# A change to a kernel

A Trainium2 kernel in raw Bass. Each change is traced through the code before it is run; then its result is given, and at the end why.

## The inputs

From the reference program:

~~~python
kernel_name = 'mk_adaln_d1_jaxref_r4_9c84b6'
~~~

The reference program's inputs, by name, type and shape:

~~~text
L0_attn_X: float32 [4, 512, 512]
L0_attn_W_in: float32 [1536, 512]
L0_attn_b_in: float32 [1536]
L0_attn_W_out: float32 [512, 512]
L0_attn_b_out: float32 [512]
L0_ffn_gate_w: float32 [64, 512]
L0_ffn_gu_w: float32 [64, 256, 512]
L0_ffn_dp_w: float32 [64, 512, 128]
L0_ffn_sh_gate_w: float32 [128, 512]
L0_ffn_sh_up_w: float32 [128, 512]
L0_ffn_sh_down_w: float32 [512, 128]
L0_ffn_sh_gate1_w: float32 [1, 512]
L0_c: float32 [4, 512]
L0_wmod: float32 [512, 3072]
~~~

## The kernel

This version passes the check below. Parts that the changes do not touch are left out, as marked.

~~~python
from contextlib import ExitStack
import numpy as np
import concourse.bass as bass
from concourse import mybir
ALU = mybir.AluOpType
ACT = mybir.ActivationFunctionType
F32 = mybir.dt.float32
BF16 = mybir.dt.bfloat16
I32 = mybir.dt.int32
U32 = mybir.dt.uint32
P = 128
BATCH = 4
SEQ = 512
D = 512
KC = D // P
TPB = SEQ // P
TOKENS = BATCH * SEQ
TILES = TOKENS // P
ROT = D // 2
HALF = ROT // 2
EXPERTS = 64
TOPK = 8
# ... lines 23 to 26 left out
WSLOTS = 4
SLOT_COLS = TOKENS // P
PAIRS = TOKENS * TOPK
XW = D + EXPERTS
EXPERT_TILES = TOKENS * TOPK // P + EXPERTS
PLAN = EXPERT_TILES + 8
ROUND = 8
AHEAD = 7
YBUFS = 4
ROUNDS = EXPERT_TILES // ROUND
assert AHEAD <= ROUND == PLAN - EXPERT_TILES
DUMMY_COL = EV * SLOT_COLS
BACK = 5
EARLY = 2
LATE = TOPK - EARLY
# ... lines 42 to 49 left out
    def __init__(self, sem, start=0):
        self.sem, self.start, self.n = sem, start, 0
# ... lines 52 to 55 left out
def build(nc, x_in, w_in, b_col, b_row, w_out, b_out, gates, experts, c_t, w_mod, tables, rope_rows,
# ... lines 57 to 63 left out
    with ctx:
        def sb(name, shape, dt=F32):
            return ctx.enter_context(nc.sbuf_tensor(name, shape, dt))
        def sem(name):
            return ctx.enter_context(nc.semaphore(name))
        x = sb("x", [P, TILES * D])
# ... lines 70 to 104 left out
        pair = sb("pair", [P, TILES, TOPK], I32)
# ... lines 106 to 112 left out
        mean_var = sb("mean_var", [P, TILES, 2])
        rstd = sb("rstd", [P, TILES])
        shift = sb("shift", [P, TILES])
        std = sb("std", [P, TILES])
# ... lines 117 to 126 left out
        topv = sb("topv", [P, TPB, TOPK])
# ... lines 128 to 137 left out
        gate_sh = sb("gate_sh", [P, TILES])
# ... lines 139 to 141 left out
        ktop = sb("ktop", [P, TILES, TOPK])
        spot = sb("spot", [P, TPB, TOPK], I32)
        spot_p = sb("spot_p", [P, TPB, TOPK], I32)
        spot_c = sb("spot_c", [P, TPB, TOPK], I32)
        place = [sb(f"place{i}", [P, TPB, TOPK], I32) for i in range(2)]
# ... lines 147 to 154 left out
        plan_f = sb("plan_f", [1, 2, PLAN])
        plan = sb("plan", [1, 2, PLAN], I32)
        cum_i = sb("cum_i", [1, EV], I32)
        rounds_f = sb("rounds_f", [1, 1])
        rounds_i = sb("rounds_i", [1, 1], I32)
        xg = [front[:, i * XW:(i + 1) * XW] for i in range(ROUND)]
        gid = sb("gid", [P, ROUND], I32)
        sid = sb("sid", [P, ROUND], I32)
        wgt = sb("wgt", [P, ROUND])
        xT = [h2T[:, i, :].rearrange("p (k t) -> p k t", k=KC) for i in range(4)]
        act, inter, iT = ([region[5][:, (2 * j + i) * P:(2 * j + i + 1) * P] for i in range(2)] for j in range(3))
        yb = [region[4][:, i * D:(i + 1) * D] for i in range(YBUFS)]
        back_at = [((0, 1, 2), (9, 10, 11)), ((3, 4, 5), (12, 13, 14)), ((6, 7, 8), (23, 24, 25)),
                   ((16, 17, 18), (26, 27, 28)), ((20, 21, 22), (29, 30, 31))]
        back_half = [[(wqkv if h[0] >= 20 else front)[:, (h[0] % 20) * D:(h[0] % 20 + LATE // 2) * D]
                      .rearrange("p (k d) -> p k d", k=LATE // 2) for h in halves] for halves in back_at]
        back = [[half[:, k, :] for half in halves for k in range(LATE // 2)] for halves in back_half]
        early = ([wo[:, i, :] for i in range(4)] + [xn[:, i, :] for i in range(4)] + [h2[:, i, :] for i in range(4)]
                 + [rows_a[:, i, :] for i in range(3)] + [rows_b[:, i, :] for i in range(2)] + [bias_kv[:, i, :] for i in range(2)]
                 + [r[:, 2 * i:2 * i + 2, :].rearrange("p a c -> p (a c)") for r in (kcos, ksin) for i in range(2)]
                 + [qcos[:, :], qsin[:, :], shared_act[:, :], shared_inter[:, :]]
                 + [shared_w[:, i * D:(i + 1) * D] for i in range(3)] + [region[5][:, i * D:(i + 1) * D] for i in (2, 3)])
        early = [early[k * TILES:(k + 1) * TILES] for k in range(EARLY)]
        assert all(len(e) == TILES for e in early)
        modr = [h2[0:BATCH, 0:3, :], h2T[0:BATCH, 0:3, :]]
        bout_r = h2[0:BATCH, 3, :]
        first = [h2T[0:BATCH, 3, :], shared_inter[0:BATCH, :]]
        mod_t = [shared_w[0:BATCH, i * D:(i + 1) * D] for i in range(3)]
        bank = [ctx.enter_context(nc.psum_tensor(f"bank{i}", [P, 512], F32)) for i in range(8)]
        mod_bank = [bank[m][0:BATCH, :] for m in (0, 1, 4, 6, 7, 0)]
        s_const = sem("s_const")
        s_cT = sem("s_cT")
        s_small = sem("s_small")
        s_wmod_part = [sem(f"s_wmod0_{k}") for k in range(KC)]
        s_wmod = [sem(f"s_wmod{i}") for i in range(NMOD)]
        s_x0 = sem("s_x0")
        s_x1 = sem("s_x1")
        s_xrest = sem("s_xrest")
        s_win = [sem("s_win_q"), sem("s_win_k"), sem("s_win_v")]
        s_att = sem("s_att")
        s_late = sem("s_late")
        s_modw = sem("s_modw")
        s_rows_a = sem("s_rows_a")
        s_rows_b = sem("s_rows_b")
        s_rows_g = sem("s_rows_g")
        s_prefill = sem("s_prefill")
        s_h2w = sem("s_h2w")
        s_kept = sem("s_kept")
        s_again = sem("s_again")
        s_scat = [sem("s_scat0"), sem("s_scat1")]
        s_tbl = [sem(f"s_tbl{i}") for i in range(4)]
        s_fill = sem("s_fill")
        s_silu = sem("s_silu")
        s_mod = sem("s_mod")
        s_modv = sem("s_modv")
        s_modT = sem("s_modT")
        s_modr = sem("s_modr")
        s_first = sem("s_first")
        s_cst = sem("s_cst")
        s_v = sem("s_v")
        s_vl = sem("s_vl")
        s_va = sem("s_va")
        s_vb = sem("s_vb")
        s_vq = sem("s_vq")
        s_vc = sem("s_vc")
        s_vd = sem("s_vd")
        s_mv = sem("s_mv")
        s_xn = sem("s_xn")
        s_pres = sem("s_pres")
        s_res = sem("s_res")
        s_tpA = sem("s_tpA")
        s_hT = sem("s_hT")
        s_kv = sem("s_kv")
        s_kvr = sem("s_kvr")
        s_kro = sem("s_kro")
        s_ksq = sem("s_ksq")
        s_kvp = sem("s_kvp")
        s_rn = sem("s_rn")
        s_q = sem("s_q")
        s_qT = sem("s_qT")
        s_qro = sem("s_qro")
        s_as = sem("s_as")
        s_ar = sem("s_ar")
        s_arow = sem("s_arow")
        s_woa = sem("s_woa")
        s_o = sem("s_o")
        s_or = sem("s_or")
        s_mv2 = sem("s_mv2")
        s_xn2 = sem("s_xn2")
        s_h2m = sem("s_h2m")
        s_shw = sem("s_shw")
        s_shg = sem("s_shg")
        s_shs = sem("s_shs")
        s_shi = sem("s_shi")
        s_shd = sem("s_shd")
        s_sht = sem("s_sht")
        s_shx = sem("s_shx")
        s_h2 = sem("s_h2")
        s_tpC = sem("s_tpC")
        s_h2T = sem("s_h2T")
# ... lines 255 to 274 left out
        s_gid = sem("s_gid")
# ... lines 276 to 296 left out
        x_tiles = x[:, :].rearrange("p (g d) -> p g d", g=TILES)
        h2_view = h2_rows[:, 0:D].rearrange("(b i p) d -> b p i d", i=TPB, p=P)
        w_view = h2_rows[:, D:XW].rearrange("(b i p) e -> b p i e", i=TPB, p=P)
        y_view = y_rows[:, :].rearrange("(g p k) d -> g p k d", p=P, k=TOPK)
# ... lines 301 to 307 left out
        LAST = BATCH - 1
        KEPT, HELD = 1, 2
        h2T_of = {0: h2T, KEPT: hT, HELD: h2T, LAST: xn}
        gate_banks = {0: 2, KEPT: 2, HELD: 4, LAST: 0}
        down_banks = {0: (2, 3, 2, 3), KEPT: (2, 3, 6, 7), HELD: (4, 5, 2, 3), LAST: (0, 1, 6, 7)}
        act_of = {0: shared_act[:, :], KEPT: shared_act[:, :], HELD: kv[:, 0, :], LAST: kv[:, 1, :]}
        inter_of = {0: shared_inter[:, :], KEPT: shared_inter[:, :], HELD: kv[:, 2, :], LAST: kv[:, 3, :]}
# ... lines 315 to 326 left out
        def _(sp):
# ... lines 328 to 351 left out
            def load_rows_b(b):
                for m in range(2):
                    sp.dma_start(rows_b[:, m, :], mod_row(3 + m, b)).then_inc(s_rows_b, 16)
            def store_rows(half):
                sp.wait_ge(s_modr, half + 1)
                sp.dma_start(mod_rows[:, :].rearrange("b (m d) -> b m d", m=NMOD)[:, 3 * half:3 * half + 3, :],
                             modr[half]).then_inc(s_modw, 16)
                sp.wait_ge(s_modw, 16 * (half + 1))
            store_rows(0)
            load_rows_a(0)
            sp.dma_start(x_tiles[:, TPB:2 * TPB, :], x_view[1]).then_inc(s_x1, 16)
            for m in range(3, NMOD):
                load_wmod(m)
            for b in range(2, BATCH):
                sp.dma_start(x_tiles[:, b * TPB:(b + 1) * TPB, :], x_view[b]).then_inc(s_xrest, 16)
            store_rows(1)
            load_rows_b(0)
            for b in range(BATCH):
                sp.dma_start(rows_g[:, b, :], mod_row(5, b)).then_inc(s_rows_g, 16)
            sp.dma_start(shared_w[:, :], experts[0]).then_inc(s_shw, 16)
            sp.wait_ge(s_fill, 3)
            sp.dma_start(slots[:, :].rearrange("(p c) w -> p (c w)", p=P), tbl[:, 0:EXPERTS * SLOT_COLS]).then_inc(s_prefill, 16)
            def next_rows_a(b):
                sp.wait_ge(s_woa, KC * b)
                sp.wait_ge(s_res, TPB * b)
                load_rows_a(b)
            next_rows_a(1)
            for b in range(BATCH):
                if b == KEPT:
                    sp.wait_ge(s_h2T, KC * (KEPT + 1))
                    sp.dma_start(h2t_kept[:, :], h2T[:, :, :].rearrange("p c s -> p (c s)")).then_inc(s_kept, 16)
                if b == LAST:
                    sp.wait_ge(s_q, KC * BATCH)
                    sp.wait_ge(s_kept, 16)
                    sp.dma_start(hT.rearrange("p c s -> p (c s)"), h2t_kept[:, :]).then_inc(s_again, 16)
                if b + 2 < BATCH:
                    next_rows_a(b + 2)
                sp.wait_ge(s_h2, TPB * (b + 1))
                sp.dma_start(h2_view[b], h2[:, :, :]).then_inc(s_h2w, 16)
                sp.wait_ge(s_wt, b + 1)
                sp.dma_start(w_view[b], wtok[:, :, :]).then_inc(s_ww, 16)
                if b + 1 < BATCH:
                    load_rows_b(b + 1)
            def load_w(e):
                slot = (e & (WSLOTS - 1)) * WROW
                sp.dma_start(wqkv[:, bass.ds(slot, WROW)], experts[bass.ds(e, 1)].rearrange("o p w -> (o p) w")).then_inc(s_w, 16)
            for e in range(1, WSLOTS + 1):
                if e > 1:
                    sp.wait_ge(s_w, 16 * (e - 1))
                load_w(e)
            for done in s_scat:
                sp.wait_ge(done, 16 * TOPK * TILES // 2)
            for i in range(4):
                n = EXPERTS * SLOT_COLS // 4
                sp.dma_start(tbl[:, SLOT_COLS + i * n:SLOT_COLS + (i + 1) * n],
                             slots[:, :].rearrange("(p c) w -> p (c w)", p=P)[:, i * n:(i + 1) * n]).then_inc(s_tbl[i], 16)
            sp.wait_ge(s_plan, 2)
            def next_w(e):
                done = sp.value_load(cum_i[0:1, bass.ds(e - WSLOTS, 1)], min_val=1, max_val=EXPERT_TILES)
                sp.wait_ge(s_d, done)
                apart(sp)
                sp.wait_ge(s_w, 16 * e - 16)
                apart(sp)
                load_w(e)
            def all_landed(e):
                tiles = sp.value_load(cum_i[0:1, e:e + 1], min_val=e, max_val=EXPERT_TILES)
                for j, landed in enumerate(s_sc):
                    sp.wait_ge(landed, ((tiles + (YBUFS - 1 - j)) >> (YBUFS.bit_length() - 1)) * 16)
                    apart(sp)
            def read_early(k, groups):
                all_landed(EXPERTS - (TOPK - 1 - k))
                for g in groups:
                    sp.dma_start(early[k][g], y_view[g, :, TOPK - 1 - k, :]).then_inc(s_early[k], 16)
            def read_back(g, h):
                sp.dma_start(back_half[g % BACK][h], y_view[g, :, h * LATE // 2:(h + 1) * LATE // 2, :]).then_inc(s_fl[g % BACK][h], 16)
            with sp.Fori(WSLOTS + 1, EXPERTS - 3) as e:
                next_w(e)
            for e in range(EXPERTS - 3, EV):
                next_w(e)
                n = e - (EXPERTS - 3)
                read_early(n // 2, range(TILES // 2 * (n % 2), TILES // 2 * (n % 2 + 1)))
            all_landed(EXPERTS - LATE // 2)
            for g in range(3):
                read_back(g, 1)
            for g in range(3, BACK):
                done = sp.value_load(cum_i[0:1, EXPERTS - BACK + g:EXPERTS - BACK + g + 1], min_val=1, max_val=EXPERT_TILES)
                sp.wait_ge(s_d, done)
                apart(sp)
                read_back(g, 1)
            sp.wait_ge(s_w, 16 * EXPERTS)
            used = rounds_used(sp)
            for landed in s_sc:
                sp.wait_ge(landed, used * (16 * ROUND // YBUFS))
            apart(sp)
            for g in range(BACK):
                read_back(g, 0)
            for g in range(TILES):
                sp.wait_ge(s_fo, g + 1)
                if g + BACK < TILES:
                    for h in range(2):
                        read_back(g + BACK, h)
                sp.dma_start(out_view[:, g:g + 1, :], x_tiles[:, g:g + 1, :]).then_inc(s_out, 16)
            sp.wait_ge(s_out, 16 * TILES)
        @block.gpsimd
        def _(pool):
            pool.iota(tbl[:, :], pattern=[[0, DUMMY_COL + 1]], base=PAIRS, channel_multiplier=0).then_inc(s_fill, 1)
            pool.iota(pair[:, :, :], pattern=[[P * TOPK, TILES], [1, TOPK]], base=0, channel_multiplier=TOPK).then_inc(s_fill, 1)
            pool.iota(first_row[:, :], pattern=[[TOKENS, EXPERTS]], base=0, channel_multiplier=0).then_inc(s_fill, 1)
            def scatter(b, first, last):
                pool.wait_ge(s_place, b + 1)
                for n in range(first, last):
                    i, k = n // TOPK, n % TOPK
                    if b == LAST and n == HT * TOPK:
                        pool.wait_ge(s_place, b + 2)
                    pool.indirect_dma_start(
                        out=slots[:, :], out_offset=bass.IndirectOffsetOnAxis(ap=place[b % 2][:, i, k:k + 1], axis=0),
                        in_=pair[:, b * TPB + i, k:k + 1], in_offset=None).then_inc(s_scat[b % 2], 16)
            def landed(b, n):
                pool.wait_ge(s_scat[b % 2], 16 * (TOPK * TPB * (b // 2) + n))
            pool.wait_ge(s_prefill, 16)
            pool.wait_ge(s_fill, 3)
            for b in range(BATCH - 1):
# ... lines 474 to 480 stand in the diff
            pool.wait_ge(s_ww, 16 * BATCH)
            pool.wait_ge(s_o, TPB * BATCH)
            pool.wait_ge(s_shg, KEPT + 1)
            def gather(t, s):
                if not (isinstance(t, int) and t < ROUND):
                    pool.wait_ge(s_T, t - ROUND + 1)
                    pool.wait_ge(s_wgt, t - ROUND + 1)
                apart(pool)
                pool.indirect_dma_start(
                    out=xg[s], out_offset=None, in_=h2_rows[:, :],
                    in_offset=bass.IndirectOffsetOnAxis(ap=gid[:, s:s + 1], axis=0),
                    bounds_check=TOKENS - 1, oob_is_err=False).then_inc(s_xg[s], 16)
            def put_rows(t, s):
                pool.wait_ge(s_sid, t + 1)
                pool.wait_ge(s_y, t + 1)
                apart(pool)
                pool.indirect_dma_start(
                    out=y_rows[:, :], out_offset=bass.IndirectOffsetOnAxis(ap=sid[:, s:s + 1], axis=0),
                    in_=yb[s % YBUFS], in_offset=None, bounds_check=PAIRS - 1,
                    oob_is_err=False).then_inc(s_sc[s % YBUFS], 16)
            for n in range(AHEAD):
                pool.wait_ge(s_gid, n + 1)
                gather(n, n)
            def round_pool(r):
                for s in range(ROUND):
                    n = s + AHEAD
                    pool.wait_ge(s_gid, r * ROUND + n + 1)
                    gather(r * ROUND + n, n % ROUND)
                    put_rows(r * ROUND + s, s)
            round_pool(0)
            used = rounds_used(pool)
            with pool.Fori(1, ROUNDS) as r:
                with pool.If(r < used):
                    round_pool(r)
            for n in range(AHEAD):
                pool.wait_ge(s_xg[n], used * 16 + 16)
        @block.scalar
        def _(sc):
            sc.wait_ge(s_cT, 16)
            sc.activation(silu_c[:, :], cT[:, :], ACT.Silu).then_inc(s_silu, 1)
            def norm1(b):
                sc.wait_ge(s_mv, b + 1)
                if b:
                    sc.wait_ge(s_tpA, KC * b)
                    sc.wait_ge(s_res, TPB * b)
                for i in range(TPB):
                    sc.activation(xn[:, i, :], x_at(b * TPB + i), ACT.Identity, bias=shift[:, b * TPB + i:b * TPB + i + 1],
                                  scale=rstd[:, b * TPB + i:b * TPB + i + 1]).then_inc(s_xn, 1)
            def turned_h(b, part=range(KC)):
                sc.wait_ge(s_modv, 1)
                if b:
                    sc.wait_ge(s_q, KC * b)
                for c in part:
                    sc.wait_ge(s_tpA, KC * b + c + 1)
                    at = c * BATCH + b
                    sc.activation(hT[:, c, :], bank[c % 2 if b else FIRST_TURN[c]][:, :], ACT.Identity, bias=firstc[:, at:at + 1],
                                  scale=firstc[:, KC * BATCH + at:KC * BATCH + at + 1]).then_inc(s_hT, 1)
            def key_norms(b, tiles=range(TPB)):
                for i in tiles:
                    sc.wait_ge(s_kro, TPB * b + i + 1)
                    if i == 0 and b:
                        sc.wait_ge(s_rn, b)
                    if i == 0 and b == 2:
                        sc.wait_ge(s_shi, 1)
                    if i or b:
                        sc.wait_ge(s_ksq, TPB * b + i)
                    sc.activation(square_junk, kb, ACT.Square, accum_out=ksq[:, i:i + 1]).then_inc(s_ksq, 1)
            def take_q(b, part=range(KC)):
                if b:
                    sc.wait_ge(s_o, TPB * b)
                else:
                    sc.wait_ge(s_small, 32)
                for c in part:
                    sc.wait_ge(s_q, KC * b + c + 1)
                    sc.activation(qT[:, c, :], bank[4 + c % 2][:, :], ACT.Identity,
                                  bias=bqc[:, c:c + 1]).then_inc(s_qT, 1)
            def norm2(b):
                if b:
                    sc.wait_ge(s_h2w, 16 * b)
                sc.wait_ge(s_mv2, b + 1)
                for i in range(TPB):
                    sc.activation(h2[:, i, :], x_at(b * TPB + i), ACT.Identity, bias=shift2[:, i:i + 1],
                                  scale=rstd2[:, i:i + 1]).then_inc(s_xn2, 1)
            def turned_h2(b, part=range(KC)):
                if b == HELD:
                    sc.wait_ge(s_kept, 16)
                elif b:
                    sc.wait_ge(s_shg, b)
                else:
                    sc.wait_ge(s_modw, 32)
                for c in part:
                    sc.wait_ge(s_tpC, KC * b + c + 1)
                    at = c * BATCH + b
                    sc.activation(h2T[:, c, :], bank[c % 2][:, :], ACT.Identity, scale=secondc[:, at:at + 1],
                                  bias=secondc[:, KC * BATCH + at:KC * BATCH + at + 1]).then_inc(s_h2T, 1)
            def norm2_half(b, j):
                if j == 0:
                    sc.wait_ge(s_h2w, 16 * b)
                sc.wait_ge(s_mv2, b + 1 + j)
                for i in range(HT * j, HT * j + HT):
                    sc.activation(h2[:, i, :], x_at(b * TPB + i), ACT.Identity, bias=shift2[:, i:i + 1],
                                  scale=rstd2[:, i:i + 1]).then_inc(s_xn2, 1)
            def turned_h2_half(b, j):
                sc.wait_ge(s_res, TPB * BATCH)
                for c in range(KC):
                    sc.wait_ge(s_tpC, KC * b + 2 * j + c // 2 + 1)
                    at = c * BATCH + b
                    sc.activation(xn[:, c, HT * P * j:HT * P * (j + 1)],
                                  bank[c // 2][:, HT * P * (c % 2):HT * P * (c % 2 + 1)], ACT.Identity,
                                  scale=secondc[:, at:at + 1],
                                  bias=secondc[:, KC * BATCH + at:KC * BATCH + at + 1]).then_inc(s_h2T, 1)
            def exponents(b):
                if b:
                    sc.wait_ge(s_wt, b)
                sc.wait_ge(s_top, b + 1)
                for i in range(TPB):
                    sc.activation(etop[:, i, :], logit[:, i, 1:EV], ACT.Exp, bias=ntop[:, i:i + 1]).then_inc(s_ex, 1)
                if b:
                    sc.wait_ge(s_gate, b)
                sc.activation(esh[:, :], logit[:, :, 0], ACT.Exp, scale=-1.0).then_inc(s_ex, 1)
            def shared_silu(b):
                sc.wait_ge(s_shg, b + 1)
                if b == KEPT:
                    sc.wait_ge(s_shi, 1)
                sc.wait_ge(s_ksq, TPB * (2 if b == 0 else BATCH))
                sc.activation(act_of[b], bank[gate_banks[b]][:, :], ACT.Silu).then_inc(s_shs, 1)
# ... lines 607 to 614 stand in the diff
                    norm2(b)
                    key_norms(b + 1, range(0, 1))
                    turned_h2(b, range(0, 2))
                    key_norms(b + 1, range(1, 2))
# ... lines 619 to 625 stand in the diff
                    norm2_half(b, 1)
# ... lines 627 to 633 stand in the diff
                if b + 2 < BATCH:
                    turned_h(b + 2, range(2, KC))
            for b in range(1, BATCH):
                shared_silu(b)
            def take_x(t, s):
                sc.wait_ge(s_T, t + 1)
                if not (isinstance(t, int) and t < 4):
                    sc.wait_ge(s_G, t - 3)
                sc.activation(h2T[:, s % 4, :], bank[s % 2][:, :], ACT.Copy).then_inc(s_xT, 1)
            def silu(t, s):
                sc.wait_ge(s_G, t + 1)
                if not (isinstance(t, int) and t < 2):
                    sc.wait_ge(s_in, t - 1)
                sc.activation(act[s % 2], bank[2 + s % 2][:, 0:INNER], ACT.Silu).then_inc(s_sl, 1)
            def own_pairs(t, r, s):
                col = sc.value_load(plan[0:1, 0, bass.ds(t, 1)], min_val=0, max_val=DUMMY_COL)
                if not (isinstance(t, int) and t < ROUND):
                    sc.wait_ge(s_in, t - ROUND + 1)
                    sc.wait_ge(s_sc[s % YBUFS], 16 * (ROUND // YBUFS) * r + 16 * (s // YBUFS - 1))
                e = ((col >> (SLOT_COLS.bit_length() - 1)) + (EXPERTS - 1)) & (EXPERTS - 1)
                sc.activation(wgt[:, s:s + 1], xg[s][:, bass.ds(e + D, 1)], ACT.Copy).then_inc(s_wgt, 1)
                sc.activation(sid[:, s:s + 1], tbl[:, bass.ds(col, 1)], ACT.Copy).then_inc(s_sid, 1)
            def round_act(r):
                for s in range(ROUND):
                    take_x(r * ROUND + s + 2, s + 2)
                    own_pairs(r * ROUND + s, r, s)
                    silu(r * ROUND + s, s)
            take_x(0, 0)
            take_x(1, 1)
            sc.wait_ge(s_plan, 2)
            for i in range(4):
                sc.wait_ge(s_tbl[i], 16)
            round_act(0)
            used = rounds_used(sc)
            with sc.Fori(1, ROUNDS) as r:
                with sc.If(r < used):
                    round_act(r)
        @block.vector
        def _(ve):
            def step(t, ins):
                ve.wait_ge(t.sem, t.mark(ins))
            t0 = Tally(s_v)
            ve.memset(ones_bf[:, :], 1.0).then_inc(s_cst, 1)
            ve.memset(ones1[:, :], 1.0).then_inc(s_cst, 1)
            ve.memset(mask[:, :, 0:1], 1.0).then_inc(s_cst, 1)
            ve.memset(seen[:, TPB, :], 0.0).then_inc(s_cst, 1)
            def one_over_root(t, n, to, last, cols=slice(0, TPB)):
# ... lines 681 to 683 left out
                for i in range(3):
                    step(t, ve.scalar_tensor_tensor(out=corr[:, n, cols], in0=to, scalar=-0.5, in1=to, op0=ALU.mult, op1=ALU.mult))
                    step(t, ve.tensor_tensor(corr[:, n, cols], corr[:, n, cols], var[:, n, cols], ALU.mult))
                    done = ve.scalar_tensor_tensor(out=to, in0=corr[:, n, cols], scalar=1.5, in1=to, op0=ALU.add, op1=ALU.mult)
                    if last is None or i < 2:
                        step(t, done)
                    else:
                        done.then_inc(last, 1)
            def stats1(b):
                t = Tally(s_vl, (2 * TPB + 13) * b)
                at = slice(b * TPB, (b + 1) * TPB)
                if b:
                    ve.wait_ge(s_mv, b)
                for i in range(TPB):
                    a = t.mark(ve.bn_stats(stats[:, i, :], x_at(b * TPB + i)))
                for i in range(TPB):
                    ve.wait_ge(s_vl, a - TPB + 1 + i)
                    apart(ve)
                    c = t.mark(ve.bn_aggr(mean_var[:, b * TPB + i, :], stats[:, i, :]))
                ve.wait_ge(s_vl, c)
                step(t, ve.tensor_scalar(var[:, 0, :], mean_var[:, at, 1], LN_EPS, None, ALU.add))
                one_over_root(t, 0, rstd[:, at], None)
                step(t, ve.tensor_tensor(std[:, at], var[:, 0, :], rstd[:, at], ALU.mult))
                ve.scalar_tensor_tensor(out=shift[:, at], in0=mean_var[:, at, 0], scalar=-1.0, in1=rstd[:, at],
                                        op0=ALU.mult, op1=ALU.mult).then_inc(s_mv, 1)
# ... lines 709 to 721 left out
            stats1(0)
# ... lines 723 to 796 left out
            def weigh_w_out(b):
                t = Tally(s_vq, VQ * b + VQ - 1)
                ve.wait_ge(s_as, b + 1)
                ve.wait_ge(s_rows_a, 48 * (b + 1))
                if b:
                    ve.wait_ge(s_woa, KC * b)
                step(t, ve.tensor_copy(asum[:, :], bank[6][:, 0:KC]))
                if b:
                    ve.wait_ge(s_o, TPB * b)
                for k in range(KC):
                    ve.scalar_tensor_tensor(out=woa[:, k, :], in0=wo[:, k, :], scalar=asum[:, k:k + 1],
                                            in1=rows_a[:, 0, :], op0=ALU.mult, op1=ALU.mult).then_inc(s_woa, 1)
# ... lines 809 to 814 left out
            def places(b):
# ... lines 816 to 829 left out
                if b >= 2:
                    ve.wait_ge(s_scat[b % 2], 16 * TOPK * TPB * (b // 2))
# ... lines 832 to 895 left out
            def places_half(b, j, t):
                at = slice(HT * j, HT * j + HT)
                ve.wait_ge(s_rk, TPB * b + HT * (j + 1))
                if j == 0:
                    ve.wait_ge(s_scat[b % 2], 16 * TOPK * TPB * (b // 2))
# ... lines 901 to 917 left out
                    ve.wait_ge(s_rk, TPB * b)
                    ve.wait_ge(s_ex, (TPB + 1) * b)
                    ve.wait_ge(s_wt, b)
                step(t, ve.tensor_copy(seen[:, 0, :], seen[:, TPB, :]))
                ve.wait_ge(s_g, TPB * (b + 1))
                step(t, ve.tensor_copy(logit[:, :, :].rearrange("p i e -> p (i e)"), bank[7][:, 0:TPB * EV]))
                apart(ve)
                for i in range(TPB):
                    c = t.mark(ve.max(topv[:, i, :], logit[:, i, 1:EV]))
                ve.wait_ge(s_vc, c)
                ve.tensor_scalar(ntop[:, :], topv[:, :, 0], -1.0, None, ALU.mult).then_inc(s_top, 1)
                for i in range(TPB):
                    t.mark(ve.match_replace(replaced[:, i, :], topv[:, i, :], logit[:, i, 1:EV], NEG))
                ve.wait_ge(s_vc, t.start + t.n)
                step(t, ve.tensor_tensor(mask[:, :, 1:EV], replaced[:, :, :], logit[:, :, 1:EV], ALU.not_equal))
                for i in range(TPB):
                    step(t, ve.tensor_tensor(seen[:, i + 1, :], seen[:, i, :], mask[:, i, :], ALU.add))
                    ve.nop().then_inc(s_mask, 1)
                assert t.n == VC, t.n
            def shared_inner(b):
                ve.wait_ge(s_shs, b + 1)
                if b == KEPT:
                    ve.wait_ge(s_shd, TPB)
                ve.tensor_tensor(inter_of[b], bank[gate_banks[b] + 1][:, :], act_of[b], ALU.mult).then_inc(s_shi, 1)
            def shared_sum(b, tiles=range(TPB)):
                ve.wait_ge(s_rows_g, 16 * BATCH)
                for i in tiles:
                    g = b * TPB + i
                    ve.wait_ge(s_shd, g + 1)
                    if g:
                        ve.wait_ge(s_shx, g)
                    ve.scalar_tensor_tensor(out=shared_out, in0=bank[down_banks[b][i]][:, :], scalar=gate_sh[:, g:g + 1],
                                            in1=rows_g[:, b, :], op0=ALU.mult, op1=ALU.mult).then_inc(s_sht, 1)
                    ve.wait_ge(s_sht, g + 1)
                    ve.tensor_tensor(x_at(g), x_at(g), shared_out, ALU.add).then_inc(s_shx, 1)
            ve.wait_ge(s_att, 16 * 3)
            keys_values(0)
            key_roots(0)
            residual(0)
            ve.wait_ge(s_x1, 16)
            stats1(1)
            away_from_zero(5, modr[1][:, 2, :])
            t0.mark(ve.tensor_scalar(modr[1][:, 0, :], mod_bank[4], 1.0, None, ALU.add))
            step(t0, ve.tensor_copy(modr[1][:, 1, :], mod_bank[3]))
            ve.nop().then_inc(s_modr, 1)
            ve.wait_ge(s_late, 16 * 4)
            rope_queries(0)
# ... lines 965 to 973 stand in the diff
                        add_x(b, i)
                        if b == 1:
                            shared_sum(0, range(i, i + 1))
                        if i + 1 < TPB:
                            residual(b + 1, range(i, i + 1))
# ... lines 979 to 986 stand in the diff
                    keys_values(b + 1, range(3, 4))
                    key_roots(b + 1)
                    weights(b)
                    rope_queries(b + 1)
                    take_sums(b + 1)
                    finish_h2(ve, b, range(0, HT))
                    weigh_w_out(b + 1)
                    finish_h2(ve, b, range(HT, TPB))
                    if b == 0:
                        shared_inner(0)
                else:
                    tb, tc, td = Tally(s_vb, VB * b), Tally(s_vc, VC * b), Tally(s_vd, VD * b)
                    add_x(b, 0, tb)
                    add_x(b, 1, tb)
                    roots2_half(b, 0, tb)
                    add_x(b, 2, tb)
                    add_x(b, 3, tb)
                    roots2_half(b, 1, tb)
                    for j in range(2):
                        choose_half(b, j, tc)
                        places_half(b, j, td)
                    finish_h2(ve, b)
                    weights(b)
                    ve.wait_ge(s_cnt, 1)
                    step(t0, ve.tensor_copy(count_i[:, :], bank[6][0:EV, 0:1]))
                    step(t0, ve.tensor_scalar(count_f[:, :], count_i[:, :], float(P - 1), None, ALU.add))
                    step(t0, ve.tensor_copy(count_i[:, :], count_f[:, :]))
                    step(t0, ve.tensor_scalar(tiles_i[:, :], count_i[:, :], 7, None, ALU.logical_shift_right))
                    step(t0, ve.tensor_copy(tiles_f[:, :], tiles_i[:, :]))
                    step(t0, ve.tensor_scalar(tiles_f[:, :], tiles_f[:, :], 1.0, None, ALU.max))
                    step(t0, ve.memset(tiles_f[0:1, :], 0.0))
                    step(t0, ve.tensor_scalar(col_step[:, :], tiles_f[:, :], -1.0, float(SLOT_COLS), ALU.mult, ALU.add))
                    ve.tensor_copy(tiles_f[:, :], tiles_f[:, :]).then_inc(s_ntile, 1)
                    ve.wait_ge(s_cum, 1)
                    step(t0, ve.tensor_copy(cum[:, :], bank[6][0:EV, 1:2]))
                    t0.mark(ve.tensor_copy(cum_i[:, :], bank[6][0:1, 8:8 + EV]))
                    step(t0, ve.tensor_scalar(rounds_f[:, :], bank[6][0:1, 8 + EV - 1:8 + EV], -1.0, None, ALU.add))
                    step(t0, ve.tensor_copy(rounds_i[:, :], rounds_f[:, :]))
                    step(t0, ve.tensor_scalar(rounds_i[:, :], rounds_i[:, :], ROUND.bit_length() - 1, None, ALU.logical_shift_right))
                    ve.tensor_scalar(past[:, :], const[0:EV, C_FLAT:C_FLAT + PLAN], cum[:, 0:1], None, ALU.is_ge).then_inc(s_past, 1)
                    shared_inner(KEPT)
                    ve.wait_ge(s_flat, 1)
                    t0.mark(ve.tensor_tensor(plan_f[:, 0, :], bank[7][0:1, 0:PLAN], const[0:1, C_FLAT:C_FLAT + PLAN], ALU.add))
                    step(t0, ve.tensor_scalar(plan_f[:, 1, :], bank[7][0:1, 256:256 + PLAN], float(EV - 1), None, ALU.min))
                    step(t0, ve.tensor_scalar(plan_f[:, 0, :], plan_f[:, 0, :], float(DUMMY_COL), None, ALU.min))
                    ve.tensor_copy(plan[:, 0, :], plan_f[:, 0, :]).then_inc(s_plan, 1)
                    ve.tensor_copy(plan[:, 1, :], plan_f[:, 1, :]).then_inc(s_plan, 1)
                    shared_inner(HELD)
                    shared_sum(KEPT)
                    shared_inner(LAST)
                    shared_sum(HELD)
            def tokens(t, n):
                col = ve.value_load(plan[0:1, 0, bass.ds(t, 1)], min_val=0, max_val=DUMMY_COL)
                if not (isinstance(t, int) and t < ROUND):
                    ve.wait_ge(s_T, t - ROUND + 1)
                ve.tensor_scalar(gid[:, n:n + 1], tbl[:, bass.ds(col, 1)], TOPK.bit_length() - 1, None,
                                 ALU.logical_shift_right).then_inc(s_gid, 1)
            def gated(t, s):
                ve.wait_ge(s_wgt, t + 1)
                ve.wait_ge(s_sl, t + 1)
                if not (isinstance(t, int) and t < 2):
                    ve.wait_ge(s_I, t - 1)
                ve.scalar_tensor_tensor(out=inter[s % 2], in0=bank[2 + s % 2][:, INNER:GU],
                                        scalar=wgt[:, s:s + 1], in1=act[s % 2],
                                        op0=ALU.mult, op1=ALU.mult).then_inc(s_in, 1)
            def take_y(t, r, s):
                ve.wait_ge(s_d, t + 1)
                if not (isinstance(t, int) and t < YBUFS):
                    ve.wait_ge(s_sc[s % YBUFS], 16 * (ROUND // YBUFS) * r + 16 * (s // YBUFS))
                ve.tensor_copy(yb[s % YBUFS], bank[4 + s % 2][:, :]).then_inc(s_y, 1)
            def take_inter(t, s):
                ve.wait_ge(s_I, t + 1)
                if not (isinstance(t, int) and t < 2):
                    ve.wait_ge(s_d, t - 1)
                ve.tensor_copy(iT[s % 2], bank[6 + s % 2][:, 0:P]).then_inc(s_iT, 1)
            def round_ve(r):
                for s in range(ROUND):
                    t = r * ROUND + s
                    tokens(t + AHEAD, (s + AHEAD) % ROUND)
                    if not (isinstance(t, int) and t < 1):
                        take_inter(t - 1, (s - 1) % 2)
                    gated(t, s)
                    if not (isinstance(t, int) and t < 2):
# ... lines 1070 to 1079 stand in the diff
                with ve.If(r < used):
                    round_ve(r)
            take_inter(used * ROUND - 1, ROUND - 1)
            take_y(used * ROUND - 2, used - 1, ROUND - 2)
            take_y(used * ROUND - 1, used - 1, ROUND - 1)
            for k in range(EARLY):
                ve.wait_ge(s_early[k], 16 * TILES)
            for g in range(TILES):
                ve.tensor_tensor(early[0][g], early[0][g], early[1][g], ALU.add).then_inc(s_esum, 1)
            tf = Tally(s_fm)
            for g in range(TILES):
                part = back[g % BACK]
                ve.wait_ge(s_fl[g % BACK][1], 16 * (g // BACK + 1))
                step(tf, ve.tensor_tensor(part[4], part[4], part[5], ALU.add))
                ve.wait_ge(s_esum, g + 1)
                step(tf, ve.tensor_tensor(part[4], part[4], early[0][g], ALU.add))
                ve.wait_ge(s_ft, g + 1)
                step(tf, ve.tensor_tensor(part[4], part[4], bank[g % BACK][:, :], ALU.add))
                step(tf, ve.tensor_tensor(part[4], part[4], rows_g[:, g // TPB, :], ALU.mult))
                ve.tensor_tensor(x_at(g), x_at(g), part[4], ALU.add).then_inc(s_fo, 1)
        @block.tensor
        def _(pe):
            pe.wait_ge(s_silu, 1)
            def modulate(m):
                if m:
                    pe.wait_ge(s_wmod[m], 16)
                for k in range(KC):
                    if m == 0:
                        pe.wait_ge(s_wmod_part[k], 16)
                    mm = pe.matmul(mod_bank[m], silu_c[:, k * BATCH:(k + 1) * BATCH], wmod[m][:, k, :],
                                   start=(k == 0), stop=(k == KC - 1))
                mm.then_inc(s_mod, 1)
            modulate(0)
            modulate(1)
            pe.wait_ge(s_const, 16)
            for c in range(KC):
                for i in range(TPB):
                    if c == 0:
                        pe.wait_ge(s_xn, i + 1)
                    mm = pe.transpose(bank[FIRST_TURN[c]][:, i * P:(i + 1) * P], xn[:, i, c * P:(c + 1) * P], ident)
                mm.then_inc(s_tpA, 1)
            pe.wait_ge(s_first, 1)
            for m in range(2):
                for c in range(KC):
                    at = (m * KC + c) * BATCH
                    mm = pe.transpose(bank[2][:, at:at + BATCH], first[m][:, c * P:(c + 1) * P], ident[0:BATCH, 0:BATCH])
            mm.then_inc(s_modT, 1)
# ... lines 1127 to 1230 left out
            def shared_gate_up(b, halves=range(2)):
# ... lines 1232 to 1234 left out
                if b == LAST:
# ... lines 1236 to 1248 left out
            def shared_down(b, tiles=range(TPB)):
                pe.wait_ge(s_shi, b + 1)
                for i in tiles:
# ... lines 1252 to 1257 left out
                    if b == LAST and i >= 2:
# ... lines 1259 to 1292 left out
            for b in range(BATCH):
# ... lines 1294 to 1299 left out
                if b == LAST:
# ... lines 1301 to 1338 left out
            shared_gate_up(LAST)
            shared_down(HELD)
            shared_down(LAST)
# ... lines 1342 to 1392 left out
            pe.wait_ge(s_shx, TILES)
# ... lines 1394 to 1404 left out
            for g in range(TILES):
# ... lines 1406 to 1460 left out
~~~

## The check

Each version is built for the chip and then run in the instruction-level simulator with its race detector on. The run must end, and the outputs must be finite and agree with the reference within bounds. A version can fail by a data race, a semaphore race, a deadlock, NaN or inf, wrong values, a read of memory that it has not written, or a refusal by the build. The simulator fills memory that was never written with NaN and refuses most reads of bytes that still belong to an earlier tile.

## Change 1, to the kernel above

~~~diff
--- before.py
+++ after.py
@@ -474,7 +474,10 @@
                 for n in range(0, TOPK * TPB, TOPK):
                     scatter(b, n, n + TOPK)
                     landed(b, n + TOPK)
-            scatter(LAST, 0, TOPK * TPB)
+            for n in range(0, TOPK * TPB, 4):
+                if n >= 8:
+                    landed(LAST, n - 4)
+                scatter(LAST, n, n + 4)
             pool.wait_ge(s_tbl[0], 16)
             pool.wait_ge(s_plan, 2)
             pool.wait_ge(s_h2w, 16 * BATCH)
@@ -607,8 +610,9 @@
             norm1(0)
             turned_h(0)
             key_norms(0)
-            take_q(0)
+            take_q(0, range(0, 3))
             norm1(1)
+            take_q(0, range(3, KC))
             turned_h(1)
             for b in range(BATCH):
                 if b + 1 < BATCH:
@@ -619,7 +623,10 @@
                     turned_h2(b, range(2, KC))
                     exponents(b)
                     key_norms(b + 1, range(2, TPB))
-                    take_q(b + 1)
+                    take_q(b + 1, range(0, 3))
+                    if b + 2 < BATCH:
+                        norm1(b + 2)
+                    take_q(b + 1, range(3, KC))
                 else:
                     norm2_half(b, 0)
                     turned_h2_half(b, 0)
@@ -627,7 +634,6 @@
                     turned_h2_half(b, 1)
                     exponents(b)
                 if b + 2 < BATCH:
-                    norm1(b + 2)
                     turned_h(b + 2, range(0, 2))
                 if b == 0:
                     shared_silu(0)
@@ -965,9 +971,8 @@
             take_sums(0)
             ve.wait_ge(s_modT, 2)
             ve.tensor_copy(secondc[:, :], bank[0][:, 0:2 * KC * BATCH]).then_inc(s_modv, 1)
+            weigh_w_out(0)
             ve.wait_ge(s_xrest, 16 * (BATCH - 2))
-            stats1(2)
-            weigh_w_out(0)
             for b in range(BATCH):
                 if b + 1 < BATCH:
                     for i in range(TPB):
@@ -979,8 +984,8 @@
                     roots2(b)
                     keys_values(b + 1, range(0, 2))
                     residual(b + 1, range(TPB - 1, TPB))
-                    if b == 0:
-                        stats1(LAST)
+                    if b + 2 < BATCH:
+                        stats1(b + 2)
                     choose(b)
                     keys_values(b + 1, range(2, 3))
                     places(b)
@@ -1070,10 +1075,11 @@
                         take_y(t - 2, r if s >= 2 else r - 1, (s - 2) % ROUND)
             shared_sum(BATCH - 1)
             ve.wait_ge(s_plan, 2)
-            for i in range(4):
-                ve.wait_ge(s_tbl[i], 16)
+            ve.wait_ge(s_tbl[0], 16)
             for n in range(AHEAD):
                 tokens(n, n)
+            for i in range(1, 4):
+                ve.wait_ge(s_tbl[i], 16)
             round_ve(0)
             used = rounds_used(ve)
             with ve.Fori(1, ROUNDS) as r:
~~~

### Trace

1. The hunks in order.
- Pool: `scatter(LAST, 0, TOPK * TPB)` becomes eight groups of four, with `landed(LAST, n - 4)` from n = 8. Touches `s_scat[1]`, `slots`, `place[1]`, `pair`.
- Scalar prologue: `take_q(0)` is split around `norm1(1)`. Touches `qT`, banks 4 and 5, `xn`.
- Scalar loop: `take_q(b + 1)` is split, with `norm1(b + 2)` between the parts.
- Scalar loop: the old `norm1(b + 2)` after `exponents(b)` is removed.
- Vector prologue: `stats1(2)` is removed and `weigh_w_out(0)` moves before the `s_xrest` wait.
- Vector loop: `stats1(LAST)` at b = 0 becomes `stats1(b + 2)` for b = 0 and 1.
- Vector, experts: the first seven `tokens` run after `s_tbl[0]` only; the waits on `s_tbl[1..3]` follow them.

2. Scatter group bounds. With TOPK = 8 and TPB = 4 there are 32 scatters, and n runs 0, 4, ..., 28. The half-way condition is `n == HT * TOPK`. The loops `range(HT * j, HT * j + HT)` for j = 0, 1 over four tiles give HT = 2, so the condition is n = 16. The group 16..19 contains it, so `s_place` >= 5 is still awaited before the second half. All 32 indices are issued once, and the final SP wait of 16 * 8 * 16 / 2 = 1024 is still reached: batches 1 and 3 give 64 scatters of 16. Coverage closes.

3. Values of `landed(LAST, n - 4)`. The line is `pool.wait_ge(s_scat[b % 2], 16 * (TOPK * TPB * (b // 2) + n))`, on `s_scat[1]` with b // 2 = 1, so the base is 32 scatters, or 512.
- n = 0: issues scatters 0..3, no wait.
- n = 4: issues 4..7, no wait.
- n = 8: waits for 16 * 36 = 576, then issues 8..11.
- n = 16: waits for 16 * 44 = 704; 16 scatters (0..15) have been issued.
- n = 28: waits for 16 * 56 = 896; 28 of the batch's scatters have been issued.
Each target is reachable, so the throttle cannot hang by count.

4. Question: which increments meet 576? Before the batch, `landed(1, 32)` waited for 512, so the base is settled. At the wait, eight scatters are in flight, each adding 16 to the same semaphore, for a possible total of 640. The target needs 64 of those 128 increments. Scatters 4..7 can supply all 64, or every scatter can supply half. The Trainium skill's DMA page says nothing orders DMAs across the 16 engines, and that two DMAs in flight on one semaphore can fill each other's count. Pool issue order therefore does not identify scatters 0..3 as complete. Scatters 0..3 have no wait of their own before 4..7 issue.

5. Was that shape present on this semaphore before? For b < LAST the loop issues eight and then runs `landed(b, n + TOPK)`, whose target equals everything issued: 128, 256, and so on. The vector waits on `s_scat[b % 2]` in `places` and `places_half` use 16 * 32 * (b // 2), the total of the earlier batch of that parity. Scatters for batch b also wait for `s_place`, so they do not overlap that target. SP waits for the full 1024. The new waits are thus the first partial waits on `s_scat`, and every one from n = 8 to 28 leaves four later scatters able to meet it.

6. Does data depend on the partial wait? `place[1]` is not rewritten after the last batch, and the scatters write `slots`, read only after SP's full 1024. The wait serves to limit the number outstanding, so values would not suffer. That harmlessness does not make the wait unambiguous: different increments can satisfy it, which is itself a checked fault.

7. Scalar prologue. `norm1(1)` waits `s_mv` >= 2, `s_tpA` >= 4, `s_res` >= 4. In the vector stream `residual(0)` and `stats1(1)` both come before `rope_queries(0)`. Chunk 3 of q is still untaken in bank 5, holding up only later PE work. The PE q lines are left out; the printed vector order shows no dependence of `stats1(1)` on chunk 3. No cycle is visible.

8. Scalar loop. At b = 0, `norm1(2)` needs `s_mv` >= 3, now from `stats1(2)`, which precedes `choose(0)`. `exponents(0)`, earlier on the scalar queue, already waits for `s_top`, which `choose(0)` raises. So `stats1(2)` is behind by then. It needs `s_res` >= 8, and `residual(1, range(3, 4))` precedes `stats1(2)`. At b = 1, `stats1(3)` precedes `choose(1)` likewise. At b = 2 there is no `norm1`. `turned_h(b + 2, ...)` still follows all four q chunks.

9. Moved statistics. `Tally(s_vl, (2 * TPB + 13) * b)` has starts 42 and 63 for b = 2 and 3, and the calls still run 0, 1, 2, 3, so tallies match. `s_xrest` >= 32 is awaited before the loop, hence before either call. `weigh_w_out(0)` reads `wo`, `rows_a` and bank 6, not the late x tiles. Closed by the unmoved `ve.wait_ge(s_xrest, 16 * (BATCH - 2))`.

10. Early tokens. `s_tbl[0]` covers columns 16..271, experts 1 to 16. The line taking `ALU.max` with 1.0 gives each expert at least one tile, so plan entries 0..6 lie in experts 1..7, columns below 128. `s_plan` >= 2 is still awaited. The real addresses miss the other three DMA ranges, and those are awaited before `round_ve(0)`. Only a checker taking the whole `value_load` range would object; `sc` still waits for all four parts.

11. Ranking. The first fault met is the partial wait on `s_scat[1]` at n = 8, present on every schedule because eight DMAs share the semaphore and only four are counted. The token reads come later and close on real columns; the reordered norms and statistics show no cycle. The forecast is a semaphore race at the last batch's scatter throttle. The remaining doubt is whether the detector treats scatters of one Pool queue as ordered.

Verdict before the run: it fails with a semaphore race (chance of passing: 27 in 100).

### Result

The version failed with a semaphore race.

~~~text
SemaphoreRace: Pool (I-931) waits for semaphore $130 s_scat1 >= 576, which can be met by Pool (I-907) (incremented it to 528), Pool (I-910) (incremented it to 544), Pool (I-913) (incremented it to 560), Pool (I-916) (incremented it to 576) and also by Pool (I-920) (incremented it to 592), Pool (I-923) (incremented it to 608), Pool (I-926) (incremented it to 624), Pool (I-929) (incremented it to 640): on hardware the wait may pass after either.
~~~

## Trying a fix

Step 4 found this: `landed(LAST, n - 4)` at n = 8 is the message's `s_scat1 >= 576`, counting increments to 528..576 while those to 592..640 are already in flight. The wait has to count everything issued, as the earlier batches' waits do: `landed(LAST, n)`.

~~~diff
--- before.py
+++ after.py
@@ -477,5 +477,5 @@
             for n in range(0, TOPK * TPB, 4):
                 if n >= 8:
-                    landed(LAST, n - 4)
+                    landed(LAST, n)
                 scatter(LAST, n, n + 4)
             pool.wait_ge(s_tbl[0], 16)
~~~

At n = 8 the target becomes 512 + 128 = 640, all that Pool has issued; at n = 28 it is 960. Later scatters follow each wait in Pool order, so no uncounted increment can meet it. At most eight scatters stay outstanding and the final 1024 is unchanged. The remaining risk is the early `tokens` read after `s_tbl[0]` only: its real columns lie below 128, but a checker using the whole register range would object. Chance of passing: 77 in 100.

The patched version passed the check.

The run confirms that the fault is gone and that the early `tokens` reads pass; the patched version was not run on a chip. The patch cures the fault but adds more order than a throttle needs. From n = 8 on, all earlier scatters must land before the next four issue, so the overlap of two groups is given up; two alternating semaphores would keep it. No hunk was tested alone.

## Why change 1 failed

An increment that a wait did not count is safe when ordered after the wait or after the counted increments. The message shows the check applying this, and the Trainium skill's DMA page says why Pool's queue gives no such order. Before the change, the last batch had no wait on `s_scat` between its scatters.

On a chip the early wait could pass (not run), but it guards no data. Only the checker objects.

The trace in hindsight. The trace reached the cause. Steps 3 and 4 decided it, and step 5 rightly contrasted the older waits, whose targets equal everything issued. Step 6 rightly separated a throttle from a data guard.

The result settles the doubt of step 11: for this wait the checker does not treat the increments of the scatters of one Pool queue as ordered. The patched version keeps the reordered norms and statistics and the early `tokens` after `s_tbl[0]`, so the conclusions of steps 7 to 10 hold in the simulator. Step 7 rested partly on left-out PE lines.

To carry over. When a change limits outstanding DMAs with a wait on their shared semaphore, compare the target with everything issued on it so far; if later DMAs may already be in flight and nothing orders their increments after the counted ones, wait for all that was issued, or alternate semaphores so that each target equals its own issued total and the groups can still overlap.
